# A change to a kernel

A Trainium2 kernel in raw Bass. Each change is traced through the code before it is run; then its result is given, and at the end why.

## The inputs

From the reference program:

~~~python
kernel_name = 'mk_adj_resnorm_d2_adj_r2_5c8205'
~~~

The reference program's inputs, by name, type and shape:

~~~text
x: float32 [2048, 256]
adj: int32 [2048, 2048]
nodemask: int32 [2048]
L0_gnn_h_target: float32 [2048, 256]
L0_gnn_ln1_scale: float32 [256]
L0_gnn_ln1_bias: float32 [256]
L0_gnn_Wq: float32 [256, 256]
L0_gnn_bq: float32 [256]
L0_gnn_Wk: float32 [256, 256]
L0_gnn_bk: float32 [256]
L0_gnn_Wv: float32 [256, 256]
L0_gnn_bv: float32 [256]
L0_gnn_Wo: float32 [256, 256]
L0_gnn_bo: float32 [256]
L0_gnn_ln2_scale: float32 [256]
L0_gnn_ln2_bias: float32 [256]
L0_gnn_W1: float32 [256, 1024]
L0_gnn_W2: float32 [1024, 256]
L1_gnn_W_w: float32 [256, 256]
L1_gnn_W_b: float32 [256]
L1_gnn_a: float32 [64, 1]
~~~

## The kernel

This version passes the check below. Parts that the changes do not touch are left out, as marked.

~~~python
import concourse.bass as bass
from concourse import mybir
from contextlib import ExitStack
P = 128
N = 2048
D = 256
H = 8
HD = D // H
NT = N // P
NC = D // P
FF = 4 * D
NF = FF // P
VW = HD + 1
PAIRS = NT // 2
NU = NT * NT
NV = NU + 6
NS = 2 * H
EPS = 1e-5
NEG = -1e30
EMPTY = -1e29
SLOPE = 0.2
AR = 4
def build(nc, ln1_sc, ln1_bc, bqc_d, Wbc, x, h_target, adj_s, nodemask, ln1_s, ln1_b, Wq, Wk, bk, Wv, bv, Wo, bo,
# ... lines 24 to 26 left out
    ALU, ACT, AX = mybir.AluOpType, mybir.ActivationFunctionType, mybir.AxisListType
    ds = bass.ds
    with ExitStack() as ctx:
        def sb(name, shape, dt=f32):
            return ctx.enter_context(nc.sbuf_tensor(name, shape, dt))
        def pb(name, shape):
            return ctx.enter_context(nc.psum_tensor(name, shape, f32))
        def sem(name):
            return ctx.enter_context(nc.semaphore(name))
        xs = sb("xs", [P, NT, D])
        ht = sb("ht", [P, NT, D])
        krows = sb("krows", [P, NT, D])
        vrows = sb("vrows", [P, NT, H * VW])
# ... lines 40 to 42 left out
        k_dram = [nc.dram_tensor(f"k_dram{l}", (N, D), f32).ap() for l in range(2)]
        v_dram = [nc.dram_tensor(f"v_dram{l}", (N, H * VW), f32).ap() for l in range(2)]
# ... lines 45 to 53 left out
        bkv = sb("bkv", [P, 2 * D])
        s1bc = sb("s1bc", [P, D])
        b1bc = sb("b1bc", [P, D])
        bobc = sb("bobc", [P, D])
        s2bc = sb("s2bc", [P, D])
        b2bc = sb("b2bc", [P, D])
# ... lines 60 to 71 left out
        before = sb("before", [P, P], bf16)
        nhalf = sb("nhalf", [P, 2 * NT])
        ioc = sb("ioc", [P, P], f16)
        ioh = sb("ioh", [P, NU], bf16)
# ... lines 76 to 83 left out
        mv = sb("mv", [P, 2 * NT, 2])
        ve = sb("ve", [P, 2 * NT])
        rstd = sb("rstd", [P, 2 * NT])
        negmean = sb("negmean", [P, 2 * NT])
        shift = sb("shift", [P, 2 * NT])
        ctx, whole = ExitStack(), ctx
        xstats = sb("xstats", [P, 2 * NT, 6])
# ... lines 91 to 104 left out
        t3 = sb("t3", [1, 1])
        xn = [sb(f"xn{r}", [P, 2, D]) for r in range(2)]
        hT = [sb(f"hT{r}", [P, 2, NC, P]) for r in range(2)]
        bhm = sb("bhm", [P, NC, P])
        ctx, group = ExitStack(), ctx
        adjb = [sb(f"adjb{r}", [P, N], i32) for r in range(AR)]
        ctx.close()
        ctx = ExitStack()
# ... lines 113 to 136 left out
        Z = [sb(f"Z{r}", [P, H * P]) for r in range(2)]
        Y = sb("Y", [P, H * P])
        Pr = [sb(f"Pr{r}", [P, H * P]) for r in range(2)]
        PTs = [sb(f"PTs{r}", [P, H * P]) for r in range(2)]
        mu = sb("mu", [P, H])
        old = [sb(f"old{r}", [P, H]) for r in range(2)]
        dm = [sb(f"dm{r}", [P, H]) for r in range(2)]
        ea = [sb(f"ea{r}", [P, H]) for r in range(2)]
        ctx.close()
        ctx = ExitStack()
        e8 = sb("e8", [P, NT, H])
        w8 = sb("w8", [P, NT, H])
        l8 = sb("l8", [P, NT, H])
        ctxr = sb("ctxr", [P, 2, D])
        tmpr = sb("tmpr", [P, 2, D])
        z = sb("z", [P, 2, D])
        y = sb("y", [P, 2, D])
        yx = sb("yx", [P, 2, D])
        ctxT = sb("ctxT", [P, 2, NC, P])
        yT = sb("yT", [P, NC, 2, P])
        h1 = sb("h1", [P, NF, 2 * P])
        x1s = sb("x1s", [P, 2, D])
        x1T = sb("x1T", [P, 2, NC, P])
        qrow = sb("qrow", [P, 2, D])
        ctx.close()
        ctx = whole
        pS = [pb(f"pS{r}", [P, H * P]) for r in range(2)]
        pPT = pb("pPT", [P, H * P])
        pKT = pb("pKT", [P, 512])
        pO = pb("pO", [P, 512])
        ld_x, ld_h, ld_w, ld_small = sem("ld_x"), sem("ld_h"), sem("ld_w"), sem("ld_small")
        ld_late = sem("ld_late")
        adj_ld = [sem(f"adj_ld{r}") for r in range(AR)]
        adj_used, consts, dconsts, waug = sem("adj_used"), sem("consts"), sem("dconsts"), sem("waug")
        ve_ready, rstd_ready = sem("ve_ready"), sem("rstd_ready")
        xn_ready, ht_done = sem("xn_ready"), sem("ht_done")
        tx_ready, hT_ready = sem("tx_ready"), sem("hT_ready")
        kvp_ready, kv_done = sem("kvp_ready"), sem("kv_done")
        qp_ready, q_done = sem("qp_ready"), sem("q_done")
        kv_stored = [sem("kv_stored0"), sem("kv_stored1")]
        any_ready, pos_ready, pay_ready = sem("any_ready"), sem("pos_ready"), sem("pay_ready")
        oh_ready, oh_used, idx_ready = sem("oh_ready"), sem("oh_used"), sem("idx_ready")
        done_ready, rows_ready = sem("done_ready"), sem("rows_ready")
        vm_ready, vm_done = sem("vm_ready"), sem("vm_done")
        phase = sem("phase")
        carrier = sem("carrier")
        out_done = sem("out_done")
        S = []
        for l in range(2):
            S.append({n: sem(f"{n}_{l}") for n in (
                "k_got0", "k_got1", "v_got0", "v_got1", "m_got0", "m_got1", "q_got0", "q_got1",
                "listed", "vlisted", "mask_ready", "kt_ready", "kt_done", "s_ready", "s_free",
                "y_ready", "z_ready", "exp_done", "ea_done", "pt_ready", "pt_done",
                "pv_done", "merged", "q_clear")})
        M = [{n: sem(f"{n}_m{l}") for n in (
            "w8_ready", "ctx_ready", "ctxT_ready", "ctxT_done", "wo_ready", "ve_ready",
            "rstd_ready", "y_ready", "yT_ready", "yT_done", "h1_ready", "h1_done", "ff_ready",
            "yx_ready", "x1_ready", "x1T_ready", "x1T_done", "h_ready", "h_done",
            "qrT_ready", "qT_done", "parts_ready", "c_ready", "relu_done", "exp_ready", "out_ready")} for l in range(2)]
        block = ctx.enter_context(nc.Block())
        def meet(e, k):
            e.drain().then_inc(phase, 1)
            e.wait_ge(phase, 5 * k)
        NORM_PARTS = [(0, 0, NT), (1, NT, NT + NT // 2), (1, NT + NT // 2, 2 * NT)]
        def load4(engine, table, p, top):
            return nc.values_load_multi_w_load_instructions(
                table[0:1, ds(p, 1), :].rearrange("o p f -> o (p f)"), engines=[engine], min_val=0,
                max_val=top)[1]
        def wait_alone(e, semaphore, value):
            e.wait_ge(semaphore, value)
            e.sem_inc(carrier, 1)
        def heads(ap, w):
            return ap.rearrange("p (h w) -> p h w", w=w)
        def values(ap):
            return heads(ap, VW)[:, :, 0:HD]
        def store_rows(g, l, j, n):
            g.dma_start(k_dram[l].rearrange("(p a) w -> p a w", a=NT)[:, ds(j, n), :],
                        krows[:, ds(j, n), :]).then_inc(kv_stored[l], 16)
            g.dma_start(v_dram[l].rearrange("(p a) w -> p a w", a=NT)[:, ds(j, n), :],
                        vrows[:, ds(j, n), :]).then_inc(kv_stored[l], 16)
        def mean_part(j):
            return qT[:, ds(j, 1), :, :].rearrange("p o c t -> p (o c t)")
        SMALL, LATE = 16 * 9, 16 * 13
        def sync_attention(sp, l):
            s = S[l]
            np_ = sp.value_load(npair[0:1, 0:1], min_val=1, max_val=NU // 2)
            def bring(u, r, j):
                sp.wait_ge(s["s_ready"], u + 1)
                for a in range(4):
                    rows = slice(HD * a, HD * a + HD)
                    sp.dma_start(qz[r][rows, a:H:4, :],
                                 qT[rows, ds(j, 1), :, :].rearrange("p o c t -> p (o c) t")
                                 ).then_inc(s[f"q_got{r}"], 16)
            sp.wait_ge(s["q_clear"], 1)
            tiles = load4(mybir.EngineType.SP, tile4, 0, NT - 1)
            bring(0, 0, tiles[2])
            bring(1, 1, tiles[3])
            with sp.Fori(0, np_) as p:
                tiles = load4(mybir.EngineType.SP, tile4, p + 1, NT - 1)
                bring(p * 2 + 2, 0, tiles[2])
                bring(p * 2 + 3, 1, tiles[3])
            for r in range(2):
                wait_alone(sp, s[f"q_got{r}"], (np_ + 1) * 64)
        @block.sync
        def _(sp):
            sp.dma_start(xs[:, :, :], x.rearrange("(p a) d -> p a d", a=NT)).then_inc(ld_x, 16)
            sp.dma_start(ht[:, :, :], h_target.rearrange("(p a) d -> p a d", a=NT)).then_inc(ld_h, 16)
            adj_v = adj_s.rearrange("(p i j) a -> p i (j a)", i=NT, j=NT)
            sp.wait_ge(ld_small, SMALL)
            for r in range(AR):
                sp.dma_start(adjb[r][:, :], adj_v[:, r, :]).then_inc(adj_ld[r], 16)
            with sp.Fori(1, NT // AR) as it:
                for r in range(AR):
                    sp.wait_ge(adj_used, it * AR + (r + 1 - AR))
                    sp.dma_start(adjb[r][:, :], adj_v[:, ds(it * AR + r, 1), :].rearrange(
                        "p i n -> p (i n)")).then_inc(adj_ld[r], 16)
            with sp.Fori(0, NT // AR) as it:
                sp.wait_ge(kv_done, it * AR + (AR + 2))
                store_rows(sp, 0, it * AR, AR)
            sp.wait_ge(kv_stored[0], 32 * NT // AR)
            meet(sp, 1)
            sync_attention(sp, 0)
            meet(sp, 2)
            with sp.Fori(0, PAIRS) as i:
                sp.wait_ge(M[0]["h_done"], i * 2 + 2)
                store_rows(sp, 1, i * 2, 2)
            sp.wait_ge(kv_stored[1], 32 * PAIRS)
            meet(sp, 3)
            sync_attention(sp, 1)
            meet(sp, 4)
            with sp.Fori(0, PAIRS) as i:
                sp.wait_ge(M[1]["out_ready"], i + 1)
                sp.dma_start(out.rearrange("(p a) d -> p a d", a=NT)[:, ds(i * 2, 2), :],
                             krows[:, ds(i * 2, 2), :]).then_inc(out_done, 16)
            sp.wait_ge(out_done, 16 * PAIRS)
        def pool_attention(g, l):
            s = S[l]
            np_ = g.value_load(npair[0:1, 0:1], min_val=1, max_val=NU // 2)
            def sources(u, r, c):
                wait_alone(g, s["mask_ready"], u + 1)
                wait_alone(g, s["kt_ready"], u + 1)
                g.tensor_copy(urow[r][:, 0:1], srow[:, ds(c, 1)])
                g.tensor_copy(uinv[r][:, :], invalid[:, ds(c, 1)])
                g.tensor_copy(urow[r][:, 1:2], mrow[:, ds(c, 1)]).then_inc(s["listed"], 1)
                wait_alone(g, s["listed"], u + 1)
                g.indirect_dma_start(Mg[r][:, :], None, adj_s,
                                     bass.IndirectOffsetOnAxis(ap=urow[r][:, 1:2], axis=0)
                                     ).then_inc(s[f"m_got{r}"], 16)
                g.indirect_dma_start(Kg[r][:, :], None, k_dram[l],
                                     bass.IndirectOffsetOnAxis(ap=urow[r][:, 0:1], axis=0)
                                     ).then_inc(s[f"k_got{r}"], 16)
            def gather_values(r):
                g.indirect_dma_start(Vg[r][:, :], None, v_dram[l],
                                     bass.IndirectOffsetOnAxis(ap=vrow[r][:, 0:1], axis=0)
                                     ).then_inc(s[f"v_got{r}"], 16)
            def source_values(u, r, c):
                wait_alone(g, s["pv_done"], u + 1)
                g.tensor_copy(vrow[r][:, 0:1], srow[:, ds(c, 1)]).then_inc(s["vlisted"], 1)
                wait_alone(g, s["vlisted"], u + 2)
                gather_values(r)
            first = g.value_load(npair[0:1, 3:4], min_val=0, max_val=NU)
            sources(0, 0, first)
            columns = load4(mybir.EngineType.Pool, col4, 0, NU)
            sources(1, 1, columns[0])
            g.memset(PTs[1][:, :], 0.0)
            g.memset(vrow[1][:, :], 0).then_inc(s["vlisted"], 1)
            wait_alone(g, s["vlisted"], 1)
            gather_values(1)
            source_values(0, 0, first)
            sources(2, 0, columns[1])
            third = g.value_load(npair[0:1, 1:2], min_val=0, max_val=NU)
            sources(3, 1, third)
            with g.Fori(0, np_) as p:
                columns = load4(mybir.EngineType.Pool, col4, p, NU)
                sources(p * 2 + 4, 0, columns[2])
                source_values(p * 2 + 1, 1, columns[0])
                sources(p * 2 + 5, 1, columns[3])
                source_values(p * 2 + 2, 0, columns[1])
            for n in ("m_got", "k_got"):
                for r in range(2):
                    wait_alone(g, s[f"{n}{r}"], (np_ + 2) * 16)
            for r in range(2):
                wait_alone(g, s[f"v_got{r}"], (np_ + 1) * 16)
        @block.gpsimd
        def _(g):
            g.memset(identf[:, :], 0.0)
            g.memset(before[:, :], 1.0)
            g.memset(onesm[:, :], 1.0 / N)
            g.memset(ones16[:, :], 1.0)
            g.memset(nhalf[:, :], -0.5)
            g.memset(ablk[:, :, :], 0.0)
            g.iota(ioc[:, :], [[1, P]], base=0, channel_multiplier=0,
                   allow_small_or_imprecise_dtypes=True)
            g.iota(ioh[:, :], [[1, NT], [0, NT]], base=0, channel_multiplier=0,
                   allow_small_or_imprecise_dtypes=True)
            g.iota(iou[:, :], [[1, NV]], base=0, channel_multiplier=0,
                   allow_small_or_imprecise_dtypes=True)
            g.drain()
            g.affine_select(out=identf[:, :], in_=identf[:, :], compare_op=ALU.not_equal, fill=1.0,
                            base=0, pattern=[[-1, P]], channel_multiplier=1)
            g.affine_select(out=before[:, :], in_=before[:, :], compare_op=ALU.is_ge, fill=0.0,
                            base=-1, pattern=[[1, P]], channel_multiplier=-1)
            g.drain().then_inc(consts, 1)
            for i, (_, lo, hi) in enumerate(NORM_PARTS):
                mine = slice(lo, hi)
                g.wait_ge(ve_ready, i + 1)
                g.tensor_tensor(rstd[:, mine], ve[:, mine], nhalf[:, mine], ALU.pow)
                g.drain()
                g.tensor_tensor(shift[:, mine], negmean[:, mine], rstd[:, mine], ALU.mult
                                ).then_inc(rstd_ready, 1)
            g.memset(vrows[:, :, HD:H * VW:VW], 1.0)
            g.iota(idp1[:, :], [[1, NT], [0, NT]], base=1, channel_multiplier=NT,
                   allow_small_or_imprecise_dtypes=True).then_inc(consts, 1)
            g.wait_ge(ld_small, SMALL)
            g.drain().then_inc(ht_done, 2)
            g.tensor_tensor(bobc[:, :], bobc[:, :], b1bc[:, :], ALU.add)
            g.drain()
            with g.Fori(0, NT // AR) as it:
                for k in range(AR):
                    j = it * AR + k
                    row = ht[:, ds(j, 1), :].rearrange("p o d -> p (o d)")
                    g.wait_ge(xn_ready, j + 1)
                    g.tensor_tensor(row, xn[k % 2][:, 1, :], s1bc[:, :], ALU.mult)
                    g.drain().then_inc(ht_done, 1)
                    g.tensor_tensor(row, row, bobc[:, :], ALU.add)
            meet(g, 1)
            pool_attention(g, 0)
            meet(g, 2)
            m = M[0]
            def average(i):
                for k in range(2):
                    mine = Oacc[:, ds(i * 2 + k, 1), :].rearrange("p o w -> p (o w)")
                    g.tensor_tensor(heads(ctxr[:, k, :], HD), values(mine),
                                    w8[:, ds(i * 2 + k, 1), :].rearrange("p o h -> p (o h)")
                                    .unsqueeze(2).broadcast_to([P, H, HD]), ALU.mult)
                    g.tensor_tensor(heads(tmpr[:, k, :], HD), heads(vmean[:, :], HD),
                                    e8[:, ds(i * 2 + k, 1), :].rearrange("p o h -> p (o h)")
                                    .unsqueeze(2).broadcast_to([P, H, HD]), ALU.mult)
                g.drain()
                g.tensor_tensor(ctxr[:, :, :], ctxr[:, :, :], tmpr[:, :, :], ALU.add
                                ).then_inc(m["ctx_ready"], 1)
            def rsqrt(count):
                g.wait_ge(m["ve_ready"], count)
                g.tensor_tensor(rstd[:, 0:2], ve[:, 0:2], nhalf[:, 0:2], ALU.pow
                                ).then_inc(m["rstd_ready"], 1)
            def residual(i):
                g.wait_ge(m["y_ready"], i + 1)
                g.tensor_tensor(yx[:, :, :], y[:, :, :], xs[:, ds(i * 2, 2), :], ALU.add
                                ).then_inc(m["yx_ready"], 1)
            g.wait_ge(m["w8_ready"], 1)
            average(0)
            g.wait_ge(m["ctxT_ready"], 1)
            average(1)
            g.memset(qrow[:, :, :], 0.0)
            g.drain()
            g.memset(qrow[:, :, 1:D:HD], 1.0)
            rsqrt(1)
            g.memset(krows[:, :, :], 0.0)
            g.drain()
            g.memset(krows[:, :, 0:D:HD], 1.0).then_inc(consts, 1)
            residual(0)
            rsqrt(2)
            with g.Fori(1, PAIRS - 1) as i:
                rsqrt(i * 2 + 1)
                average(i + 1)
                residual(i)
                rsqrt(i * 2 + 2)
            rsqrt(PAIRS * 2 - 1)
            residual(PAIRS - 1)
            rsqrt(PAIRS * 2)
            meet(g, 3)
            pool_attention(g, 1)
# ... lines 409 to 411 left out
            def parts(i):
                for k in range(2):
                    j = ds(i * 2 + k, 1)
                    g.tensor_tensor(heads(krows[:, j, :].rearrange("p o d -> p (o d)"), HD),
                                    values(Oacc[:, j, :].rearrange("p o w -> p (o w)")),
                                    w8[:, j, :].rearrange("p o h -> p (o h)").unsqueeze(2)
                                    .broadcast_to([P, H, HD]), ALU.mult)
                    last = g.tensor_tensor(heads(mean_part(i * 2 + k), HD), heads(vmean[:, :], HD),
                                           e8[:, j, :].rearrange("p o h -> p (o h)")
                                           .unsqueeze(2).broadcast_to([P, H, HD]), ALU.mult)
                last.then_inc(m["parts_ready"], 1)
            def norm(i):
                pair = ds(i * 2, 2)
                wait_alone(g, m["ve_ready"], i + 1)
                g.tensor_tensor(rstd[:, pair], ve[:, pair], nhalf[:, 0:2], ALU.pow)
                g.drain()
                g.tensor_tensor(shift[:, pair], negmean[:, pair], rstd[:, pair], ALU.mult
                                ).then_inc(m["rstd_ready"], 1)
            for i in range(4):
                parts(i)
            with g.Fori(0, PAIRS - 4) as i:
                norm(i)
                parts(i + 4)
            for i in range(PAIRS - 4, PAIRS):
                norm(i)
        def bcast(ap):
            return ap.partition_broadcast(P)
        def act_attention(act, l):
# ... lines 440 to 446 left out
            def keys(u, r):
                act.wait_ge(s["kt_ready"], u + 3)
                act.wait_ge(s["s_ready"], u + 1)
                act.activation(KTs[r][:, :], pKT[:, 0:D], ACT.Copy).then_inc(s["kt_done"], 1)
            def slope(u, r):
                act.wait_ge(s["s_ready"], u + 3)
                act.wait_ge(s["s_free"], u + 2)
                act.activation(Y[:, :], pS[r][:, :], ACT.Copy, scale=SLOPE).then_inc(s["y_ready"], 1)
            def weights(u, r):
                act.wait_ge(s["z_ready"], u + 3)
                act.wait_ge(s["pt_ready"], u + 1)
                act.activation(Pr[r][:, :], Z[r][:, :], ACT.Exp).then_inc(s["exp_done"], 1)
                act.activation(ea[r][:, :], dm[r][:, :], ACT.Exp).then_inc(s["ea_done"], 1)
            def transposed(u, r):
                act.wait_ge(s["pt_ready"], u + 3)
                act.wait_ge(s["pv_done"], u + 1)
                act.activation(PTs[r][:, :], pPT[:, :], ACT.Copy).then_inc(s["pt_done"], 1)
# ... lines 464 to 468 left out
            keys(2, 0)
            with act.Fori(0, np_) as p:
                for r in range(2):
                    u = p * 2 + r
# ... lines 473 to 478 left out
        def _(act):
            def small(dst, src):
                act.dma_start(dst, src).then_inc(ld_small, 16)
            def late(dst, src):
                act.dma_start(dst, src).then_inc(ld_late, 16)
            def rows(w):
                return w.rearrange("(c p) n -> p c n", p=P)
            act.dma_start(wkv[:, :, 0:D], rows(Wk)).then_inc(ld_w, 16)
            act.dma_start(wkv[:, :, D:2 * D], rows(Wv)).then_inc(ld_w, 16)
            act.dma_start(wq[:, :, :], rows(Wq)).then_inc(ld_w, 16)
            small(s1c[:, :], ln1_sc)
            small(b1c[:, :], ln1_bc)
# ... lines 491 to 493 left out
            small(bkv[:, D:2 * D], bcast(bv))
            small(s1bc[:, :], bcast(ln1_s))
            small(b1bc[:, :], bcast(ln1_b))
            small(bobc[:, :], bcast(bo))
            late(bhc[:, :], Wbc)
            for q in range(4):
# ... lines 500 to 511 left out
            def normalise(j, r):
                wait_alone(act, tx_ready, j + 1)
                wait_alone(act, ht_done, j + 1)
                for i, src in enumerate((xs, ht)):
                    last = act.activation(xn[r][:, i, :], src[:, ds(j, 1), :].rearrange("p o d -> p (o d)"),
                                          ACT.Identity, bias=shift[:, ds(j + i * NT, 1)],
                                          scale=rstd[:, ds(j + i * NT, 1)])
                last.then_inc(xn_ready, 1)
            def scale(j, r):
                act.wait_ge(tx_ready, j + 3)
                act.wait_ge(qp_ready, j + 1)
                for i in range(2):
                    for c in range(NC):
                        last = act.activation(
                            hT[r][:, i, c, :], pS[r][:, (2 * i + c) * P:(2 * i + c + 1) * P],
                            ACT.Identity, bias=b1c[:, c:c + 1], scale=s1c[:, c:c + 1])
                last.then_inc(hT_ready, 1)
            def queries(j, r):
                act.wait_ge(qp_ready, j + 3)
                for c in range(NC):
                    last = act.activation(
                        qT[:, ds(j, 1), c, :].rearrange("p o t -> p (o t)"),
                        (pKT, pO)[r][:, c * P:(c + 1) * P],
                        ACT.Identity, bias=bqc[:, c:c + 1], scale=float(HD) ** -0.5)
                last.then_inc(q_done, 1)
            act.wait_ge(rstd_ready, 2)
            for r in range(2):
                normalise(r, r)
            act.wait_ge(ld_small, SMALL)
            act.wait_ge(dconsts, 1)
            scale(0, 0)
            normalise(2, 0)
            act.wait_ge(rstd_ready, len(NORM_PARTS))
            def step(j, r):
                scale(j + 1, 1 - r)
                queries(j, r)
            with act.Fori(0, NT // 2 - 2) as it:
                for r in range(2):
                    step(it * 2 + r, r)
                    normalise(it * 2 + (r + 3), 1 - r)
            step(NT - 4, 0)
            normalise(NT - 1, 1)
            step(NT - 3, 1)
            step(NT - 2, 0)
            queries(NT - 1, 1)
            meet(act, 1)
            act_attention(act, 0)
            meet(act, 2)
            m = M[0]
            act.preload_act_table(ACT.Gelu_apprx_tanh)
            def turned(i, src, dst, ready, done):
                act.wait_ge(m[ready], i + 1)
                act.activation(dst, src, ACT.Copy).then_inc(m[done], 1)
            def turned_ctx(i):
                turned(i, pS[0][:, 0:512], ctxT[:, :, :, :].rearrange("p k c t -> p (k c t)"),
                       "ctxT_ready", "ctxT_done")
            def turned_y(i):
                turned(i, pS[1][:, 0:512], yT[:, :, :, :].rearrange("p c k t -> p (c k t)"),
                       "yT_ready", "yT_done")
            def turned_x1(i):
                act.wait_ge(m["x1_ready"], i + 1)
                act.activation(xs[:, ds(i * 2, 2), :], x1s[:, :, :], ACT.Copy)
                turned(i, pKT[:, :], x1T[:, :, :, :].rearrange("p k c t -> p (k c t)"),
                       "x1T_ready", "x1T_done")
            def turned_q(i):
                turned(i, pKT[:, :], qT[:, ds(i * 2, 2), :, :].rearrange("p k c t -> p (k c t)"),
                       "qrT_ready", "qT_done")
            def gelu(i, part=range(NF // 2)):
                for f in part:
                    act.wait_ge(m["h1_ready"], i * (NF // 2) + (f + 1))
                    act.activation(h1[:, 2 * f:2 * f + 2, :].rearrange("p f t -> p (f t)"),
                                   (pS[1][:, 512:1024], pPT[:, 0:512])[f % 2],
                                   ACT.Gelu_apprx_tanh).then_inc(m["h1_done"], 1)
# ... lines 585 to 589 left out
            turned_y(1)
            with act.Fori(1, PAIRS - 1) as i:
                gelu(i, range(NF // 2 - 1))
                turned_x1(i - 1)
# ... lines 594 to 607 left out
            def exponentials(i):
                e = vrows[:, ds(i * 2, 2), 0:D]
                wait_alone(act, m["c_ready"], i + 1)
                act.activation(e, krows[:, ds(i * 2, 2), :], ACT.Relu, scale=-1.0
                               ).then_inc(m["relu_done"], 1)
                wait_alone(act, m["relu_done"], i + 1)
                act.activation(e, e, ACT.Exp, scale=-1.0).then_inc(m["exp_ready"], 1)
            def normalised(i):
                wait_alone(act, m["rstd_ready"], i + 1)
                for k in range(2):
                    j = i * 2 + k
                    last = act.activation(krows[:, ds(j, 1), :], ht[:, ds(j, 1), :], ACT.Identity,
                                          bias=shift[:, ds(j, 1)], scale=rstd[:, ds(j, 1)])
                last.then_inc(m["out_ready"], 1)
            exponentials(0)
            with act.Fori(0, PAIRS - 1) as i:
                exponentials(i + 1)
                normalised(i)
            normalised(PAIRS - 1)
        def vector_attention(v, l):
# ... lines 628 to 641 left out
            def per_tile(a, j):
                return a[:, ds(j, 1), :].rearrange("p o w -> p (o w)")
            def mask(u, r, half):
                v.wait_ge(s[f"m_got{r}"], half * 16 + 16)
                v.wait_ge(s["s_ready"], u + 1)
                v.tensor_scalar(Mb[r][:, :], Mg[r][:, :], 0.0, uinv[r][:, 0:1], ALU.is_equal, ALU.max
                                ).then_inc(s["mask_ready"], 1)
            def leak(u, r):
                v.wait_ge(s["y_ready"], u + 1)
                v.wait_ge(s["exp_done"], u + 1)
                v.tensor_tensor(Z[r][:, :], pS[r][:, :], Y[:, :], ALU.max).then_inc(s["s_free"], 1)
            def add(u, j):
                mine = per_tile(Oacc, j)
                v.wait_ge(s["pv_done"], u + 3)
                v.tensor_tensor(mine, mine, pO[:, 0:H * VW], ALU.add).then_inc(s["merged"], 1)
            def rescale(u, r, j):
                mine = per_tile(Oacc, j)
                v.wait_ge(s["ea_done"], u + 2)
                v.tensor_tensor(heads(mine, VW), heads(mine, VW),
                                ea[r][:, :].unsqueeze(2).broadcast_to([P, H, VW]), ALU.mult)
            def step(p, r, tiles):
                u = p * 2 + r
                scores = Z[r] if l else pS[r]
                v.wait_ge(s["s_free" if l else "s_ready"], u + 3)
                v.tensor_reduce(mu[:, :], heads(scores[:, :], P), AX.X, ALU.max)
                kept = per_tile(macc, tiles[2])
                v.tensor_copy(old[r][:, :], kept)
                v.drain()
                v.tensor_tensor(kept, mu[:, :], old[r][:, :], ALU.max)
                rescale(u - 2, r, tiles[0])
                v.drain()
                v.wait_ge(s["exp_done"], u + 1)
                v.tensor_tensor(dm[r][:, :], old[r][:, :], kept, ALU.subtract)
                v.tensor_tensor(heads(Z[r][:, :], P), heads(scores[:, :], P),
                                kept.unsqueeze(2).broadcast_to([P, H, P]), ALU.subtract
                                ).then_inc(s["z_ready"], 1)
                if r == 1:
                    v.load(ahead, tile4[0:1, ds(p + 1, 1), :].rearrange("o p f -> o (p f)"))
                add(u - 2, tiles[0])
                if l == 1:
                    leak(u + 1, 1 - r)
# ... lines 683 to 687 left out
            v.load(ahead, tile4[0:1, 0, :])
            with v.Fori(0, np_) as p:
                tiles = [v.snap(a, min_val=0, max_val=NT - 1) for a in ahead]
                for r in range(2):
# ... lines 692 to 699 left out
        def averaging_weights(v, ready):
            sums = Oacc[:, :, :].rearrange("p j (h w) -> p j h w", w=VW)[:, :, :, HD]
            v.tensor_scalar(e8[:, :, :], macc[:, :, :], EMPTY, None, ALU.is_lt)
            v.drain()
            v.tensor_tensor(l8[:, :, :], e8[:, :, :], sums, ALU.add)
            v.tensor_scalar(w8[:, :, :], e8[:, :, :], -1.0, 1.0, ALU.mult, ALU.add)
            v.drain()
            v.reciprocal(l8[:, :, :], l8[:, :, :])
            v.drain()
            v.tensor_tensor(w8[:, :, :], w8[:, :, :], l8[:, :, :], ALU.mult).then_inc(ready, 1)
        def statistics(v, rows, ready):
            v.drain()
            for k in range(2):
                v.bn_stats(stats[:, k, :], rows[:, k, :])
            v.drain()
            for k in range(2):
                v.bn_aggr(mv[:, k, :], stats[:, k, :])
            v.drain()
            v.tensor_scalar(ve[:, 0:2], mv[:, 0:2, 1], EPS, None, ALU.add).then_inc(ready, 1)
        def between(v):
            m = M[0]
            def norm2(i, count):
                v.wait_ge(m["wo_ready"], i + 1)
                v.tensor_tensor(z[:, :, :], pS[0][:, 512:1024].rearrange("p (k d) -> p k d", k=2),
                                ht[:, ds(i * 2, 2), :], ALU.add)
                statistics(v, z, m["ve_ready"])
                v.wait_ge(m["rstd_ready"], count)
                for k in range(2):
                    v.tensor_scalar(y[:, k, :], z[:, k, :], mv[:, k, 0:1], rstd[:, k:k + 1],
                                    ALU.subtract, ALU.mult)
                v.drain()
                for k in range(2):
                    v.scalar_tensor_tensor(y[:, k, :], y[:, k, :], tm[:, ds(i * 2 + k, 1)],
                                           s2bc[:, :], ALU.mult, ALU.mult)
                v.drain()
                for k in range(2):
                    v.scalar_tensor_tensor(y[:, k, :], b2bc[:, :], tm[:, ds(i * 2 + k, 1)],
                                           y[:, k, :], ALU.mult, ALU.add)
                v.drain().then_inc(m["y_ready"], 1)
            def norm3(i, count):
                v.wait_ge(m["yx_ready"], i + 1)
                v.wait_ge(m["ff_ready"], i + 1)
                v.tensor_tensor(z[:, :, :], pPT[:, 512:1024].rearrange("p (k d) -> p k d", k=2),
                                yx[:, :, :], ALU.add)
                statistics(v, z, m["ve_ready"])
                v.wait_ge(m["rstd_ready"], count)
                for k in range(2):
                    v.tensor_scalar(x1s[:, k, :], z[:, k, :], mv[:, k, 0:1], rstd[:, k:k + 1],
                                    ALU.subtract, ALU.mult)
                v.drain().then_inc(m["x1_ready"], 1)
            def values_scores(i):
                for k in range(2):
                    v.wait_ge(m["h_ready"], i * 2 + (k + 1))
                    j, h = i * 2 + k, (pO, pS[1])[k]
                    v.tensor_tensor(values(vrows[:, ds(j, 1), :].rearrange("p o d -> p (o d)")),
                                    heads(h[:, 0:D], HD), heads(bh[:, 0:D], HD), ALU.add)
                    v.tensor_tensor(qrow[:, k, 0:D:HD], h[:, D:D + H], bh[:, D:D + H], ALU.add)
                    v.tensor_tensor(krows[:, ds(j, 1), 1:D:HD].rearrange("p o h -> p (o h)"),
                                    h[:, D + H:D + NS], bh[:, D + H:D + NS], ALU.add)
                    v.drain().then_inc(m["h_done"], 1)
# ... lines 760 to 764 left out
            v.wait_ge(consts, 2)
            with v.Fori(1, PAIRS - 1) as i:
                norm3(i - 1, i * 2 + 1)
                values_scores(i - 1)
# ... lines 769 to 775 left out
        def ending(v):
            m = M[1]
            def average(i):
                pair = krows[:, ds(i * 2, 2), :].rearrange("p k d -> p (k d)")
                v.wait_ge(m["parts_ready"], i + 1)
                v.tensor_tensor(pair, pair, qT[:, ds(i * 2, 2), :, :].rearrange("p k c t -> p (k c t)"),
                                ALU.add).then_inc(m["c_ready"], 1)
            def positive(i):
                v.scalar_tensor_tensor(ht[:, ds(i * 2, 2), :], krows[:, ds(i * 2, 2), :], 0.0,
                                       xs[:, ds(i * 2, 2), :], ALU.max, ALU.add)
            def negative(i):
                v.wait_ge(m["exp_ready"], i + 1)
                v.scalar_tensor_tensor(ht[:, ds(i * 2, 2), :], vrows[:, ds(i * 2, 2), 0:D], -1.0,
                                       ht[:, ds(i * 2, 2), :], ALU.add, ALU.add)
            def moments(i):
                for k in range(2):
                    v.bn_stats(stats[:, k, :], ht[:, ds(i * 2 + k, 1), :].rearrange("p o d -> p (o d)"))
            def gather_moments():
                for k in range(2):
                    v.bn_aggr(mv[:, k, :], stats[:, k, :])
            def hand_over(i):
                v.tensor_scalar(negmean[:, ds(i * 2, 2)], mv[:, 0:2, 0], -1.0, None, ALU.mult)
                v.tensor_scalar(ve[:, ds(i * 2, 2)], mv[:, 0:2, 1], EPS, None, ALU.add
                                ).then_inc(m["ve_ready"], 1)
            averaging_weights(v, m["w8_ready"])
            v.drain()
            average(0)
            v.drain()
            positive(0)
            average(1)
            v.drain()
            with v.Fori(0, PAIRS - 2) as i:
                negative(i)
                positive(i + 1)
                v.drain()
                moments(i)
                average(i + 2)
                v.drain()
                gather_moments()
                v.drain()
                hand_over(i)
            negative(PAIRS - 2)
            positive(PAIRS - 1)
            v.drain()
            moments(PAIRS - 2)
            v.drain()
            gather_moments()
            v.drain()
            hand_over(PAIRS - 2)
            negative(PAIRS - 1)
            v.drain()
            moments(PAIRS - 1)
            v.drain()
            gather_moments()
            v.drain()
            hand_over(PAIRS - 1)
        @block.vector
        def _(v):
            for i, lo, hi in NORM_PARTS:
                v.wait_ge((ld_x, ld_h)[i], 16)
                for n in range(lo, hi):
                    v.bn_stats(xstats[:, n, :], (xs, ht)[i][:, n % NT, :])
                v.drain()
                for n in range(lo, hi):
                    v.bn_aggr(mv[:, n, :], xstats[:, n, :])
                v.drain()
                v.tensor_scalar(negmean[:, lo:hi], mv[:, lo:hi, 0], -1.0, None, ALU.mult)
                v.tensor_scalar(ve[:, lo:hi], mv[:, lo:hi, 1], EPS, None, ALU.add
                                ).then_inc(ve_ready, 1)
            v.wait_ge(ld_small, SMALL)
            v.tensor_scalar(tm[:, :], nmi[:, :], 1.0, None, ALU.is_equal)
            v.tensor_scalar(bqc[:, :], bqc[:, :], float(HD) ** -0.5, None, ALU.mult)
            v.wait_ge(consts, 1)
            v.tensor_copy(identb[:, :], identf[:, :])
            v.tensor_scalar(negi[:, :, :], identf[:, :].unsqueeze(1).broadcast_to([P, 4, P]), NEG,
                            None, ALU.mult)
            v.drain().then_inc(dconsts, 1)
            v.drain().then_inc(kv_done, 2)
            with v.Fori(0, NT // AR) as it:
                def edges(j, k):
                    v.wait_ge(adj_ld[k], it * 16 + 16)
                    v.tensor_reduce(anyf[:, ds(j * NT, NT)],
                                    adjb[k][:, :].rearrange("p (j a) -> p j a", a=P), AX.X, ALU.max,
                                    apply_absolute_value=True).then_inc(adj_used, 1)
                def keys_values(j, r):
                    v.wait_ge(kvp_ready, j + 1)
                    kvp = pPT[:, 512 * r:512 * r + 512]
                    v.scalar_tensor_tensor(krows[:, ds(j, 1), :].rearrange("p o d -> p (o d)"),
                                           kvp[:, 0:D], tm[:, ds(j, 1)], bkv[:, 0:D],
                                           ALU.mult, ALU.add)
                    v.scalar_tensor_tensor(values(vrows[:, ds(j, 1), :].rearrange("p o d -> p (o d)")),
                                           heads(kvp[:, D:2 * D], HD), tm[:, ds(j, 1)],
                                           heads(bkv[:, D:2 * D], HD),
                                           ALU.mult, ALU.add).then_inc(kv_done, 1)
                for k in range(AR):
                    edges(it * AR + k, k)
                    keys_values(it * AR + k, k % 2)
            v.drain()
            v.tensor_scalar(any16[:, :], anyf[:, :], 0.0, None, ALU.is_gt).then_inc(any_ready, 1)
            v.wait_ge(ld_late, LATE)
            for c in range(NC):
                for q in range(4):
                    rows = slice(HD * q, HD * q + HD)
                    for i in range(2):
                        h = i * H + 4 * c + q
# ... lines 881 to 885 left out
            v.scalar_tensor_tensor(place[:, :], pS[0][:, 512:512 + NU], 1.0, any16[:, :],
                                   ALU.add, ALU.mult)
            v.drain()
            v.tensor_scalar(placei[:, :], place[:, :], float(P - 1), None, ALU.add)
# ... lines 890 to 896 left out
            for b in range(NT):
                last = v.scalar_tensor_tensor(pay[:, :, b], hif[:, :], float(b + 1), idp1[:, :],
                                              ALU.is_equal, ALU.mult)
            last.then_inc(pay_ready, 1)
            with v.Fori(0, NT // 2) as it:
                for r in range(2):
                    j = it * 2 + r
                    v.wait_ge(oh_used, j + 1)
                    v.tensor_tensor(oneh[r][:, :, :], ioc[:, :].unsqueeze(1).broadcast_to([P, NT, P]),
# ... lines 906 to 915 left out
            v.drain()
            v.tensor_tensor_scan(incl[:, :], tmp16[:, 0, :], nbf[:, :], 0.0, ALU.mult, ALU.add)
            v.drain()
            v.tensor_tensor(tmp16[:, 0, :], incl[:, :], identf[:, 0:NT], ALU.mult)
            v.tensor_tensor(tmp16[:, 1, :], nbf[:, :], identf[:, 0:NT], ALU.mult)
            v.drain()
            v.tensor_reduce(inclq[:, 0:2], tmp16[:, :, :], AX.X, ALU.add)
# ... lines 923 to 935 left out
            v.tensor_copy(srow[:, 1:], srcf[:, :])
            v.scalar_tensor_tensor(mrow[:, 1:], srcf[:, :], float(NT), ioh[:, :], ALU.mult, ALU.add)
            v.wait_ge(rows_ready, 1)
            tile_of, units_before = pKT[0:1, 0:NV], pO[0:1, 0:NV]
            v.scalar_tensor_tensor(t0[:, :], tile_of, float(NT), iou[0:1, :], ALU.mult, ALU.add)
            v.tensor_scalar(t1[:, :], iou[0:1, :], incl[0:1, NT - 1:NT], None, ALU.is_lt)
            v.tensor_scalar(t2[:, :], tile_of, float(NT - 1), None, ALU.min)
# ... lines 943 to 947 left out
            v.drain()
            v.tensor_tensor(ucol[:, :], t0[:, :], t1[:, :], ALU.mult)
            v.tensor_copy(npair[:, 1:2], t3[:, :])
            v.drain()
# ... lines 952 to 974 left out
        def mean_values(pe):
            for j in range(NT):
                last = pe.matmul(heads(pS[0][:, 0:D], HD), onesm[:, :], values(vrows[:, j, :]),
                                 start=(j == 0), stop=(j == NT - 1))
            last.then_inc(vm_ready, 1)
        def tensor_attention(pe, l):
# ... lines 981 to 986 left out
            def keys_there(u, r, half):
                pe.wait_ge(s[f"k_got{r}"], half * 16 + 16)
                pe.wait_ge(s["kt_done"], u + 1)
            def turn_keys(r):
                for c in range(NC):
                    last = pe.transpose(pKT[:, c * P:(c + 1) * P], Kg[r][:, c * P:(c + 1) * P],
                                        identf[:, :])
                last.then_inc(s["kt_ready"], 1)
# ... lines 995 to 1008 left out
            def weights_there(u):
                pe.wait_ge(s["pt_done"], u + 1)
                pe.wait_ge(s["exp_done"], u + 3)
            def turn_weights(r):
                for h in range(H):
                    last = pe.transpose(pPT[:, h * P:(h + 1) * P], Pr[r][:, h * P:(h + 1) * P],
                                        identf[:, :])
                last.then_inc(s["pt_ready"], 1)
            def values_there(u, r, half):
                pe.wait_ge(s["pt_done"], u + 2)
                pe.wait_ge(s[f"v_got{r}"], half * 16 + 16)
                pe.wait_ge(s["merged"], u + 2)
            def weigh(r):
                for h in range(H):
                    last = pe.matmul(pO[:, h * VW:(h + 1) * VW], PTs[r][:, h * P:(h + 1) * P],
                                     Vg[r][:, h * VW:(h + 1) * VW], start=True, stop=True)
                last.then_inc(s["pv_done"], 1)
# ... lines 1026 to 1030 left out
            turn_keys(0)
            with pe.Fori(0, np_) as p:
                for r in range(2):
                    u = p * 2 + r
# ... lines 1035 to 1043 left out
        def dense(pe):
            m = M[0]
            def turn(dst, rows, order, ready):
                for b, (k, c) in enumerate(order):
                    last = pe.transpose(dst[:, b * P:(b + 1) * P], rows[:, k, c * P:(c + 1) * P],
                                        identf[:, :])
                last.then_inc(ready, 1)
            by_tile = [(k, c) for k in range(2) for c in range(NC)]
            by_chunk = [(k, c) for c in range(NC) for k in range(2)]
            def turn_ctx(i):
                pe.wait_ge(m["ctx_ready"], i + 1)
                turn(pS[0], ctxr, by_tile, m["ctxT_ready"])
            def project_out(i):
                pe.wait_ge(m["ctxT_done"], i + 1)
                for k in range(2):
                    for c in range(NC):
                        last = pe.matmul(pS[0][:, 512 + D * k:512 + D * (k + 1)], ctxT[:, k, c, :],
                                         wo[:, c, :], start=(c == 0), stop=(c == NC - 1))
                last.then_inc(m["wo_ready"], 1)
            def turn_y(i):
                pe.wait_ge(m["y_ready"], i + 1)
                turn(pS[1], y, by_chunk, m["yT_ready"])
            def widen(i, part=range(NF)):
                pe.wait_ge(m["yT_done"], i + 1)
                for f in part:
                    if f % 2 == 0 and f >= 4:
                        pe.wait_ge(m["h1_done"], i * (NF // 2) + (f // 2 - 1))
# ... lines 1071 to 1076 left out
                    if f % 2:
                        last.then_inc(m["h1_ready"], 1)
            def narrow(i, part=range(2 * NF)):
                pe.wait_ge(m["h1_done"], i * (NF // 2) + NF // 2)
                for k, f in [(n // NF, n % NF) for n in part]:
                    last = pe.matmul(pPT[:, 512 + D * k:512 + D * (k + 1)],
                                     h1[:, f, k * P:(k + 1) * P], w2[:, f, :],
                                     start=(f == 0), stop=(f == NF - 1))
                if 2 * NF - 1 in part:
                    last.then_inc(m["ff_ready"], 1)
            def turn_x1(i):
                pe.wait_ge(m["x1_ready"], i + 1)
                pe.wait_ge(m["qT_done"], i + 1)
                turn(pKT, x1s, by_tile, m["x1T_ready"])
            def project_values(i):
                pe.wait_ge(m["x1T_done"], i + 1)
                for k in range(2):
                    for c in range(NC):
                        last = pe.matmul((pO, pS[1])[k][:, 0:D + NS], x1T[:, k, c, :], wwT[:, c, :],
                                         start=(c == 0), stop=(c == NC - 1))
                    last.then_inc(m["h_ready"], 1)
            def turn_queries(i):
                pe.wait_ge(m["h_done"], i * 2 + 2)
                turn(pKT, qrow, by_tile, m["qrT_ready"])
            turn_ctx(0)
            project_out(0)
            turn_ctx(1)
            pe.wait_ge(m["ve_ready"], 1)
            project_out(1)
            turn_y(0)
            widen(0)
            narrow(0)
            turn_y(1)
            with pe.Fori(1, PAIRS - 1) as i:
                widen(i, range(NF - 2))
                turn_x1(i - 1)
# ... lines 1113 to 1133 left out
        def _(pe):
            pe.drain().then_inc(tx_ready, 2)
            pe.drain().then_inc(qp_ready, 2)
            pe.wait_ge(consts, 1)
            pe.wait_ge(ld_w, 16 * 3)
            if True:
                def turn(j, r):
                    pe.wait_ge(xn_ready, j + 1)
                    pe.wait_ge(hT_ready, j + 1)
                    for i in range(2):
                        for c in range(NC):
                            last = pe.transpose(pS[r][:, (2 * i + c) * P:(2 * i + c + 1) * P],
                                                xn[r][:, i, c * P:(c + 1) * P], identf[:, :])
                    last.then_inc(tx_ready, 1)
                def project(j, r):
# ... lines 1149 to 1161 left out
                turn(0, 0)
                with pe.Fori(0, NT // 2 - 1) as it:
                    for r in range(2):
                        turn(it * 2 + (r + 1), 1 - r)
                        project(it * 2 + r, r)
                turn(NT - 1, 1)
                project(NT - 2, 0)
# ... lines 1169 to 1175 left out
            for i in range(NT - 1):
                mine = any16[:, NT * i:NT * (i + 1)]
                last = pe.matmul(pS[0][:, 512 + NT * (i + 1):512 + NU].rearrange("p (n j) -> p n j", j=NT),
                                 ones16[:, :], mine.unsqueeze(1).broadcast_to([P, NT - 1 - i, NT]),
                                 start=False, stop=(i == NT - 2), skip_group_check=True)
            for i in range(NT):
# ... lines 1182 to 1218 left out
def kernel(x, adj, nodemask, L0_gnn_h_target, L0_gnn_ln1_scale, L0_gnn_ln1_bias, L0_gnn_Wq,
# ... lines 1220 to 1225 left out
    def by_chunk(a, width):
        return np.asarray(a).reshape(-1, width).T
# ... lines 1228 to 1239 left out
    args = {k: nc.dram_tensor(f"in_{k}", a.shape, mybir.dt.from_np(a.dtype),
                              kind="ExternalInput").ap() for k, a in host.items()}
    args["out"] = nc.dram_tensor("out_0", (N, D), mybir.dt.float32, kind="ExternalOutput").ap()
# ... lines 1243 to 1246 left out
~~~

## The check

Each version is built for the chip and then run in the instruction-level simulator with its race detector on. The run must end, and the outputs must be finite and agree with the reference within bounds. A version can fail by a data race, a semaphore race, a deadlock, NaN or inf, wrong values, a read of memory that it has not written, or a refusal by the build. The simulator fills memory that was never written with NaN and refuses most reads of bytes that still belong to an earlier tile.

## Change 1, to the kernel above

~~~diff
--- before.py
+++ after.py
@@ -164,7 +164,8 @@
         pPT = pb("pPT", [P, H * P])
         pKT = pb("pKT", [P, 512])
         pO = pb("pO", [P, 512])
-        ld_x, ld_h, ld_w, ld_small = sem("ld_x"), sem("ld_h"), sem("ld_w"), sem("ld_small")
+        ld_x, ld_h = [[sem(f"{n}{part}") for part in range(2)] for n in ("ld_x", "ld_h")]
+        ld_w, ld_small = sem("ld_w"), sem("ld_small")
         ld_late = sem("ld_late")
         adj_ld = [sem(f"adj_ld{r}") for r in range(AR)]
         adj_used, consts, dconsts, waug = sem("adj_used"), sem("consts"), sem("dconsts"), sem("waug")
@@ -197,7 +198,7 @@
         def meet(e, k):
             e.drain().then_inc(phase, 1)
             e.wait_ge(phase, 5 * k)
-        NORM_PARTS = [(0, 0, NT), (1, NT, NT + NT // 2), (1, NT + NT // 2, 2 * NT)]
+        NORM_PARTS = [(0, 0, AR), (1, NT, NT + AR), (0, AR, NT), (1, NT + AR, 2 * NT)]
         def load4(engine, table, p, top):
             return nc.values_load_multi_w_load_instructions(
                 table[0:1, ds(p, 1), :].rearrange("o p f -> o (p f)"), engines=[engine], min_val=0,
@@ -239,8 +240,11 @@
                 wait_alone(sp, s[f"q_got{r}"], (np_ + 1) * 64)
         @block.sync
         def _(sp):
-            sp.dma_start(xs[:, :, :], x.rearrange("(p a) d -> p a d", a=NT)).then_inc(ld_x, 16)
-            sp.dma_start(ht[:, :, :], h_target.rearrange("(p a) d -> p a d", a=NT)).then_inc(ld_h, 16)
+            for part, (lo, hi) in enumerate(((0, AR), (AR, NT))):
+                sp.dma_start(xs[:, lo:hi, :], x.rearrange("(p a) d -> p a d", a=NT)[:, lo:hi, :]
+                             ).then_inc(ld_x[part], 16)
+                sp.dma_start(ht[:, lo:hi, :], h_target.rearrange("(p a) d -> p a d", a=NT)[:, lo:hi, :]
+                             ).then_inc(ld_h[part], 16)
             adj_v = adj_s.rearrange("(p i j) a -> p i (j a)", i=NT, j=NT)
             sp.wait_ge(ld_small, SMALL)
             for r in range(AR):
@@ -337,28 +341,35 @@
             g.affine_select(out=before[:, :], in_=before[:, :], compare_op=ALU.is_ge, fill=0.0,
                             base=-1, pattern=[[1, P]], channel_multiplier=-1)
             g.drain().then_inc(consts, 1)
-            for i, (_, lo, hi) in enumerate(NORM_PARTS):
-                mine = slice(lo, hi)
-                g.wait_ge(ve_ready, i + 1)
-                g.tensor_tensor(rstd[:, mine], ve[:, mine], nhalf[:, mine], ALU.pow)
+            def rsqrt(n):
+                _, lo, hi = NORM_PARTS[n]
+                g.wait_ge(ve_ready, n + 1)
+                g.tensor_tensor(rstd[:, lo:hi], ve[:, lo:hi], nhalf[:, lo:hi], ALU.pow)
                 g.drain()
-                g.tensor_tensor(shift[:, mine], negmean[:, mine], rstd[:, mine], ALU.mult
+                g.tensor_tensor(shift[:, lo:hi], negmean[:, lo:hi], rstd[:, lo:hi], ALU.mult
                                 ).then_inc(rstd_ready, 1)
+            def residual(j, r):
+                row = ht[:, ds(j, 1), :].rearrange("p o d -> p (o d)")
+                g.wait_ge(xn_ready, j + 1)
+                g.tensor_tensor(row, xn[r][:, 1, :], s1bc[:, :], ALU.mult)
+                g.drain().then_inc(ht_done, 1)
+                g.tensor_tensor(row, row, bobc[:, :], ALU.add)
+            rsqrt(0)
+            rsqrt(1)
+            g.drain().then_inc(ht_done, 2)
             g.memset(vrows[:, :, HD:H * VW:VW], 1.0)
             g.iota(idp1[:, :], [[1, NT], [0, NT]], base=1, channel_multiplier=NT,
                    allow_small_or_imprecise_dtypes=True).then_inc(consts, 1)
             g.wait_ge(ld_small, SMALL)
-            g.drain().then_inc(ht_done, 2)
             g.tensor_tensor(bobc[:, :], bobc[:, :], b1bc[:, :], ALU.add)
             g.drain()
-            with g.Fori(0, NT // AR) as it:
-                for k in range(AR):
-                    j = it * AR + k
-                    row = ht[:, ds(j, 1), :].rearrange("p o d -> p (o d)")
-                    g.wait_ge(xn_ready, j + 1)
-                    g.tensor_tensor(row, xn[k % 2][:, 1, :], s1bc[:, :], ALU.mult)
-                    g.drain().then_inc(ht_done, 1)
-                    g.tensor_tensor(row, row, bobc[:, :], ALU.add)
+            for j in range(2):
+                residual(j, j)
+            rsqrt(2)
+            rsqrt(3)
+            with g.Fori(1, NT // 2) as it:
+                for r in range(2):
+                    residual(it * 2 + r, r)
             meet(g, 1)
             pool_attention(g, 0)
             meet(g, 2)
@@ -541,13 +552,13 @@
             act.wait_ge(dconsts, 1)
             scale(0, 0)
             normalise(2, 0)
-            act.wait_ge(rstd_ready, len(NORM_PARTS))
             def step(j, r):
                 scale(j + 1, 1 - r)
                 queries(j, r)
             with act.Fori(0, NT // 2 - 2) as it:
                 for r in range(2):
                     step(it * 2 + r, r)
+                    act.wait_ge(rstd_ready, len(NORM_PARTS))
                     normalise(it * 2 + (r + 3), 1 - r)
             step(NT - 4, 0)
             normalise(NT - 1, 1)
@@ -831,8 +842,8 @@
             hand_over(PAIRS - 1)
         @block.vector
         def _(v):
-            for i, lo, hi in NORM_PARTS:
-                v.wait_ge((ld_x, ld_h)[i], 16)
+            for n, (i, lo, hi) in enumerate(NORM_PARTS):
+                v.wait_ge((ld_x, ld_h)[i][n // 2], 16)
                 for n in range(lo, hi):
                     v.bn_stats(xstats[:, n, :], (xs, ht)[i][:, n % NT, :])
                 v.drain()
~~~

### Trace

1. The hunks in order.
- Semaphores: `ld_x` and `ld_h` become lists of two, named ld_x0, ld_x1, ld_h0, ld_h1. `ld_w` and `ld_small` keep their names.
- `NORM_PARTS` becomes (0,0,4), (1,16,20), (0,4,16), (1,20,32), with NT = 16 and AR = 4.
- SP: two loads become four, into xs/ht rows 0:4 and then 4:16.
- Pool: `rsqrt(n)` and `residual(j, r)` are defined. The order becomes rsqrt 0 and 1, `ht_done` +2, the memset and iota, the bobc sum, residuals 0 and 1, rsqrt 2 and 3, then a loop of residuals. It touches rstd, shift, ht, xn, `rstd_ready` and `ht_done`.
- Activation: the wait for `rstd_ready` 4 moves into the loop, before each `normalise`.
- Vector: the load wait takes index `[n // 2]`.

2. Loads and semaphores. `for part, (lo, hi) in enumerate(((0, AR), (AR, NT)))` gives part 0 rows 0..3 and part 1 rows 4..15 on both sides, so the shapes are [128,4,256] and [128,12,256]. Each of the four DMAs has a semaphore of its own and adds 16. The Trainium skill (DMA: Bandwidth & Descriptors) warns that two DMAs in flight on one semaphore can satisfy a wait with mixed increments. Could a wait for 16 be met that way here? No: one DMA feeds each semaphore. The printed declarations give 38 + 2·24 + 2·26 = 138 semaphores before and 140 after.

3. Vector waits. The loop variable is reused: `for n, (i, lo, hi)` encloses `for n in range(lo, hi)`. Does the inner n spoil `n // 2`? The wait is evaluated before the inner loops, and `enumerate` rebinds n each trip.
- n=0: `ld_x[0]`, reads xs rows 0..3.
- n=1: `ld_h[0]`, n 16..19, `n % NT` gives ht rows 0..3.
- n=2: `ld_x[1]`, xs rows 4..15.
- n=3: `ld_h[1]`, n 20..31 gives ht rows 4..15.
Every read row has been landed by the awaited DMA. The four slices cover 0..31 once each. `ve_ready` ends at 4.

4. Pool rstd and shift. `rsqrt(0)` waits for `ve_ready` 1, writes rstd 0:4, drains, writes shift 0:4 and raises `rstd_ready` to 1. `rsqrt(1)` covers 16:20 and raises it to 2. nhalf is 32 wide, so slice 20:32 is inside. negmean is written on Vector before the ve instruction that increments, and VectorE is strict FIFO. nhalf was memset ahead of two drains. All operands are SBUF, which Pool may access.

5. Names. `def rsqrt(count)` and `def residual(i)` appear again later in the same function. Does a call reach the wrong one? Python binds at execution: the early calls run before the later `def` lines, and the later calls (`rsqrt(1)`, `residual(0)`) run after them. No function called in between refers to either name, so both uses resolve properly.

6. Activation, first trips. `act.wait_ge(rstd_ready, 2)` now means parts 0 and 1 are ready: columns 0..3 and 16..19. `normalise(0, 0)` reads columns 0 and 16, `normalise(1, 1)` 1 and 17, and `normalise(2, 0)` 2 and 18. All are in the ready set. The last one precedes the wait for 4, which would matter if its row were above 3; it is 2. In the loop, it=0, r=0 runs `step(0, 0)`, then waits for 4, then `normalise(3, 1)`. Rows 4 and up therefore come after every shift column. A middle trip, it=3, r=1, normalises row 10. The last, it=5, r=1, normalises row 14, and row 15 follows the loop. The xs and ht bytes are ordered through `rstd_ready`, `ve_ready` and the load semaphores.

7. Is Pool's write to rstd/shift 4:16 and 20:32 concurrent with Activation reading columns 0..2 and 16..18? Yes, possibly, but the columns are disjoint. Vector likewise writes ve and negmean at columns 4:16 and 20:32 while Pool reads 0:4 and 16:20; also disjoint.

8. Residuals before the later statistics. `residual(0, 0)` writes ht row 0 and `residual(1, 1)` row 1 while Vector may be on part 3. Part 3 reads ht rows 4..15. Part 1 read rows 0..3, and `rsqrt(1)` waited for `ve_ready` 2, raised after the Vector drain that follows those reads. Activation's read of row j is ordered by `g.wait_ge(xn_ready, j + 1)`. The DMA still filling ht rows 4..15 touches other bytes. Rows 2..15 are rewritten only after `rsqrt(3)`, which waits for `ve_ready` 4. No unordered pair remains on ht.

9. xn reuse. Start: `ht_done` = 2. `normalise(0)` and `(1)` need 1 and 2. `normalise(2, 0)` needs `tx_ready` 3 (turn of tile 0) and `ht_done` 3, raised by the drain after residual 0 has read `xn[0]`. The Pool loop runs it=1..7, j=2..15, with r equal to j's parity. `ht_done` ends at 18, and the last need is 16 for row 15. Moving the +2 earlier only says that empty buffers are free, which holds.

10. Deadlock. Pool reaches residual 0 after `ld_small` SMALL, and xn_ready 1 and 2 need only `rstd_ready` 2, `tx_ready` 2 (PE's first drain) and `ht_done` 2. Pool's second `rsqrt` pair waits only on Vector parts 2 and 3, and these wait only on loads. SP issues all four loads before its first wait. Activation's wait for 4 follows `step(0, 0)`, whose PE work on tiles 0 and 1 uses xn values already made. The waits of `project` are partly left out; nothing printed makes PE or Vector need row 3 before `step(0, 0)`. At it=0 Pool can deliver 4 with residuals 0 and 1 done, since these need only xn_ready 2. No cycle appears.

11. The ones column of vrows. `g.memset(vrows[:, :, HD:H * VW:VW], 1.0)` now follows `ht_done` +2 instead of preceding it. Could SP store row blocks before it? SP's first `store_rows` needs `kv_done` 6, four tiles past the initial 2. Tile 3 needs `normalise(3, 1)`, hence `ht_done` 4, raised by a drain after the memset. Vector writes only columns 0:HD of each head, so the memset and `keys_values` touch different elements.

12. The memset and the `idp1` iota may now run while Vector still uses xstats for parts 2 and 3; before, all parts came first. Does `idp1` lie over xstats? Its declaration is left out, so its placement cannot be read. vrows is in the outer region. The `consts` count still goes 1, then 2, from Pool alone. bobc and b1bc are read after SMALL, and a drain separates the bobc sum from residual 0.

13. Added wait on Activation. `act.wait_ge(rstd_ready, 4)` precedes a `wait_alone`, the same shape as `wait_ge(rstd_ready, 2)` before `normalise(0, 0)`. The semaphore never falls, so later trips pass at once. Increments come from one queue with drains between, so a value of 4 means all four parts.

14. Weighing. No printed line gives a fault. The riskiest new access is Pool's rewrite of ht rows 0 and 1 before the last statistics part. It is closed by `g.wait_ge(ve_ready, n + 1)` in `rsqrt(1)` together with part 3 reading only rows 4..15. The residual doubt is the unseen placement of `idp1`. The forecast is a pass.

Verdict before the run: it passes the check (chance of passing: 90 in 100).

### Result

The version passed the check.

## Why change 1 passed

A near version failed with a semaphore race:

~~~text
SemaphoreRace: DVE (I-2125) waits for semaphore $100 ld_x >= 16, which can be met by SP (I-52) (incremented it to 16) and also by SP (I-54) (incremented it to 32): on hardware the wait may pass after either.
~~~

From that version to this one:

~~~diff
--- before.py
+++ after.py
@@ -165,5 +165,6 @@
         pKT = pb("pKT", [P, 512])
         pO = pb("pO", [P, 512])
-        ld_x, ld_h, ld_w, ld_small = sem("ld_x"), sem("ld_h"), sem("ld_w"), sem("ld_small")
+        ld_x, ld_h = [[sem(f"{n}{part}") for part in range(2)] for n in ("ld_x", "ld_h")]
+        ld_w, ld_small = sem("ld_w"), sem("ld_small")
         ld_late = sem("ld_late")
         adj_ld = [sem(f"adj_ld{r}") for r in range(AR)]
@@ -240,9 +241,9 @@
         @block.sync
         def _(sp):
-            for lo, hi in ((0, AR), (AR, NT)):
+            for part, (lo, hi) in enumerate(((0, AR), (AR, NT))):
                 sp.dma_start(xs[:, lo:hi, :], x.rearrange("(p a) d -> p a d", a=NT)[:, lo:hi, :]
-                             ).then_inc(ld_x, 16)
+                             ).then_inc(ld_x[part], 16)
                 sp.dma_start(ht[:, lo:hi, :], h_target.rearrange("(p a) d -> p a d", a=NT)[:, lo:hi, :]
-                             ).then_inc(ld_h, 16)
+                             ).then_inc(ld_h[part], 16)
             adj_v = adj_s.rearrange("(p i j) a -> p i (j a)", i=NT, j=NT)
             sp.wait_ge(ld_small, SMALL)
@@ -843,5 +844,5 @@
         def _(v):
             for n, (i, lo, hi) in enumerate(NORM_PARTS):
-                v.wait_ge((ld_x, ld_h)[i], 16 + 16 * (n // 2))
+                v.wait_ge((ld_x, ld_h)[i][n // 2], 16)
                 for n in range(lo, hi):
                     v.bn_stats(xstats[:, n, :], (xs, ht)[i][:, n % NT, :])
~~~

The likeliest break was splitting each load in two while Vector starts on the first part. In the near version both xs loads did `.then_inc(ld_x, 16)`, with no SP wait between them, and Vector's first wait came to `16 + 16 * 0` = 16. The message names exactly this: `ld_x >= 16` "can be met by SP (I-52) … and also by SP (I-54)". The same pattern stood on `ld_h`, which the message does not name.

The Trainium skill (DMA: Bandwidth & Descriptors) gives the rule: one completion counts engines that finish independently, so increments from two DMAs in flight can together fill a wait before the first has landed. It asks for one semaphore per in-flight slot. The second wait, for 32, needed both full counts.

Here `.then_inc(ld_x[part], 16)` and `v.wait_ge((ld_x, ld_h)[i][n // 2], 16)` give each load its own semaphore. Parts n = 0, 1 wait for index 0 and read rows 0 to 3; n = 2, 3 wait for index 1 and read rows 4 to 15.

Activation needs the later columns from row 4 on; its wait for `len(NORM_PARTS)` = 4 stands before `normalise(3, 1)`.

The trace in hindsight. Step 2 decided it, with step 3 matching rows to waits and step 6 the columns. Recounted: 38 + 48 + 52 = 138 semaphores, then 140; `ht_done` reaches 2 + 16 = 18; the loop normalises rows 3 to 14, row 15 after it.

Step 10 rested partly on the left-out lines of `project`, and step 12 left open where `idp1` lies relative to `xstats`. The simulator pass shows that neither led to a hang or a reported race there. It does not settle the chip, on which nothing was run.

To carry over. When one DMA load is split into parts that are in flight together and a consumer waits for the first part alone, check that each part increments its own semaphore and that each wait picks the one for the rows it reads.
